# A change to a kernel

A Trainium2 kernel in raw Bass. Each change is traced through the code before it is run; then its result is given, and at the end why.

## The inputs

From the reference program:

~~~python
kernel_name = 'mk_vit_tower_cls_d1_tok_img768_r4_acf3f7'
~~~

The reference program's inputs, by name, type and shape:

~~~text
x: float32 [64, 3, 224, 224]
cls_tok: float32 [1, 1, 192]
L0_tok_ln_gamma: float32 [3840]
L0_tok_ln_beta: float32 [3840]
L0_tok_W: float32 [3840, 192]
L0_tok_b: float32 [192]
L0_attn_W_qkv: float32 [192, 576]
L0_attn_b_qkv: float32 [576]
L0_attn_W_out: float32 [192, 192]
L0_attn_b_out: float32 [192]
L0_ffn_switch_w: float32 [192, 8]
L0_ffn_switch_b: float32 [8]
L0_ffn_w1: float32 [8, 192, 768]
L0_ffn_b1: float32 [8, 768]
L0_ffn_w2: float32 [8, 768, 192]
L0_ffn_b2: float32 [8, 192]
~~~

## The kernel

This version passes the check below. Parts that the changes do not touch are left out, as marked.

~~~python
from contextlib import ExitStack
import concourse.bass as bass
from concourse import mybir
F32, F16, U32 = mybir.dt.float32, mybir.dt.float16, mybir.dt.uint32
ALU, ACT, AX = mybir.AluOpType, mybir.ActivationFunctionType, mybir.AxisListType
P = 128
IMAGES, SIDE, PATCH, CH = 64, 14, 16, 3
PATCHES = SIDE * SIDE
TOK = PATCHES + 1
REST = PATCHES - P
D, HEADS, HD = 192, 12, 16
TERMS = PATCH * PATCH * CH * 5
FULL, EVEN = 97, 96
KP, KT, SHIFTS = 121, 8, 5
GT = 256
EXPERTS, FF = 8, 768
NTOK = IMAGES * TOK
CAP = int(1.25 * NTOK / EXPERTS)
REC = 196
EPS = 1e-5
SCALE = 64.0
NF = D + EXPERTS
W_SW, W_V = 2 * D, 2 * D + EXPERTS
NW = 3 * D + EXPERTS
REST2 = REST + 2
FAR = float(1 << 22)
PT = 2 * P
PAIRS = (NTOK + EXPERTS * (PT - 1)) // PT
REGION = (NTOK // P + 3) * P
# ... lines 30 to 40 stand in the diff
        name, n = s if isinstance(s, tuple) else (s, 1)
# ... lines 42 to 50 stand in the diff
def starts(s):
    return isinstance(s, int) and s < 0
class Sems:
# ... lines 54 to 59 left out
def wait(eng, sem, value):
    if not (isinstance(value, int) and value <= 0):
        eng.wait_ge(sem, value)
def build(nc, xt, wraw, graw, braw, tokb, cls, wqkv, bqkv, wout, bout, wsw, bsw, w1, b1, w2, b2, consts, consts3, out):
    ctx = ExitStack()
    with ctx:
        sb = lambda name, shape, dt=F32: area.enter_context(nc.sbuf_tensor(name, shape, dt))
        area = ctx
        S = Sems(nc, ctx)
        hp = nc.dram_tensor("hp", (IMAGES * PATCHES, D), F32).ap()
        cst = sb("cst", [P, N_CONST])
        ident = cst[:, C_ID:C_ID + P]
# ... lines 72 to 78 stand in the diff
        xsq = sb("xsq", [KP, KT, GT])
        xss = sb("xss", [KP, GT])
        wr = sb("wr", [KP, KT, SHIFTS, D])
# ... lines 82 to 84 left out
        wfs = sb("wfs", [KP, 2, KT, D + 1], F16)
        xs = sb("xs", [KP, 2, KT, GT], F16)
        brow = sb("brow", [P, D])
        brow0 = sb("brow0", [P, D])
        xst = sb("xst", [P, 2, 4, 2])
# ... lines 90 to 96 stand in the diff
        t1 = sb("t1", [P, 2, 4, 256], F16)
        t2 = sb("t2", [P, 2, 256])
        trih = sb("trih", [P, P], F16)
# ... lines 100 to 117 left out
        kms = sb("kms", [P, 2, 6, 256], F16)
        qt = sb("qt", [P, 6, 256], F16)
        q2t = sb("q2t", [P, 6, 256], F16)
        va = sb("va", [P, 2, 2, HEADS, 32])
        pt = sb("pt", [P, 2, HEADS, TOK])
# ... lines 123 to 129 left out
        code = sb("code", [P, 2, 2])
        oh = sb("oh", [P, 2, 2, EXPERTS], F16)
        cum = sb("cum", [P, 2, 2, EXPERTS], F16)
# ... lines 133 to 142 stand in the diff
        early.close()
        area = ctx
        c3 = sb("c3", [P, N_CONST3])
# ... lines 146 to 151 stand in the diff
        sel = sb("sel", [P, P])
        vals = sb("vals", [P, 4, PAIRS])
# ... lines 154 to 166 stand in the diff
        hh = sb("hh", [P, 2, FT * PT], F16)
# ... lines 168 to 183 stand in the diff
        def run_images(eng, step, prepare=None):
            for s in range(-1, 7):
                step(s, s % 2, s // 2)
                if s < 0 and prepare is not None:
                    prepare()
            with eng.Fori(0, (IMAGES - 8) // 2) as i:
                step(2 * i + 7, 1, i + 3)
                step(2 * i + 8, 0, i + 4)
            for s in range(IMAGES - 1, IMAGES + 4):
# ... lines 193 to 203 left out
        def _(sp):
# ... lines 205 to 219 left out
            for at, c, n, w, b in ((0, 0, 2 * D, wqkv, bqkv), (W_V, 2 * D, D, wqkv, bqkv), (W_SW, 0, EXPERTS, wsw, None)):
                sp.dma_start(wstage[:, 0, at:at + n], w[0:P, c:c + n]).then_inc(S["ws_in"], 16)
# ... lines 222 to 257 left out
        def _(pool):
# ... lines 259 to 272 left out
            def step(s, p, half):
                (a, b, m, c, d), (on_a, on_b, on_m, on_c, on_d) = images_of(s)
                def pixels_low():
                    if embeds(s):
                        pool.wait_ge(S["xs_hi"], s + 2)
                        wait(pool, S["embed"], 4 * (s + 1))
                        at = slice(KT // 2, KT)
# ... lines 280 to 341 left out
                def rotated_low(t):
                    if on_b:
                        pool.wait_ge(S["qk_hi"], 2 * b + t + 1)
                        src = qk[:, t, :].rearrange("p (w h r) -> p w h r", w=2, r=HD)
# ... lines 346 to 360 left out
                        pool.tensor_copy(pall[:, 0, :, bass.ds(d, 1)], rec[:, p, :, D + 2:D + 3]).then_inc(S["pall"], 1)
                        pool.tensor_copy(pall[:, 1, :, bass.ds(d, 1)], code[:, 1, :].unsqueeze(2)).then_inc(S["pall"], 1)
# ... lines 363 to 389 left out
        def _(act):
# ... lines 391 to 395 left out
            def embedding_high():
                for k in range(2):
                    at = slice(KT // 2 * k, KT // 2 * (k + 1))
# ... lines 399 to 406 left out
            def step(s, p, half):
# ... lines 408 to 480 left out
                def again(t):
# ... lines 482 to 521 left out
        def _(pe):
# ... lines 523 to 525 left out
            def bias(k):
                pe.wait_ge(S[f"w_in{k}"], 16)
                for n in range(SHIFTS):
                    rows = KP if n == 0 else FULL
                    last = pe.matmul(ps[:, 4, 0:D], gb[0:rows, 1, k, n:n + 1].broadcast_to([rows, P]), wr[0:rows, k, n, :],
# ... lines 531 to 542 left out
            def weights():
                pe.wait_ge(S["ws_in"], 16 * 13)
                for k in range(2):
                    o, at = ps[:, k, 0:NW // 2], slice(NW // 2 * k, NW // 2 * (k + 1))
# ... lines 547 to 575 left out
            def step(s, p, half):
# ... lines 577 to 677 left out
                def maxima(u):
                    if on_m:
                        pe.wait_ge(S["q_cp"], 2 * m + (1 if u < 3 else 2))
                        wait(pe, S["s_max"], 6 * m + u)
                        for q in range(2):
                            for i in range(2):
                                r = slice(64 * i, 64 * i + 64)
                                last = pe.matmul(ps[:, i, q * TOK:(q + 1) * TOK], qt[r, u, q * P:(q + 1) * P], kms[r, p, u, 0:TOK], start=True, stop=True)
# ... lines 686 to 696 left out
                def arrive():
                    if on_a:
# ... lines 699 to 701 left out
                        for t, n in enumerate((P, REST2)):
                            for c, src in enumerate((s1[0:n, t, 0, 0:P], s1[0:n, t, 1, 0:P], s1[0:n, t, 1, P:256], s1[0:n, t, 0, P:256])):
                                last = pe.transpose(half6[:, c, t * P:t * P + n], src, idh[0:n, 0:n])
                        last.then_inc(S["t1_ps"], 1)
                def prefix():
                    if on_d:
# ... lines 708 to 712 left out
                        for t in range(2):
                            o = ps[:, 4, 256 + t * EXPERTS:256 + (t + 1) * EXPERTS]
                            pe.matmul(o, trih[:, :], oh[:, p, t, :], start=True, stop=False)
                            last = pe.matmul(o, oneh[:, :], cum[:, p, t, :], start=False, stop=True)
# ... lines 717 to 754 left out
        def _(dve):
# ... lines 756 to 778 left out
            for k in range(2):
                at = slice(KT // 2 * k, KT // 2 * (k + 1))
                dve.scalar_tensor_tensor(out=wf[:, at, 0:D], in0=ps[0:KP, 7, 0:D].unsqueeze(1).broadcast_to([KP, KT // 2, D]),
                                         scalar=cst[0:KP, C_CENTRE:C_CENTRE + 1], in1=wf[:, at, 0:D], op0=ALU.mult, op1=ALU.add).then_inc(S["prep"], 1)
            for k in range(2):
                at = slice(KT // 2 * k, KT // 2 * (k + 1))
# ... lines 785 to 795 left out
            def weights():
                for n in range(2):
                    at = slice(NW // 2 * n, NW // 2 * (n + 1))
# ... lines 799 to 816 left out
            class Norm:
                def __init__(self, x, i, n, name):
                    self.x, self.i, self.n, self.name = x, i, n, name
                def sums(self):
# ... lines 821 to 827 left out
            def step(s, p, half):
# ... lines 829 to 834 left out
                def pixels_low():
                    if embeds(s) and not starts(s):
                        dve.wait_ge(S["xs_hi"], s + 2)
                        wait(dve, S["embed"], 4 * (s + 1) - 1)
                        at = slice(0, KT // 2)
# ... lines 840 to 893 left out
                def sums(u):
# ... lines 895 to 963 left out
                def added():
                    if on_d:
# ... lines 966 to 968 left out
                        two = ps[:, 5, 0:2 * NF].rearrange("p (t d) -> p t d", t=2)
# ... lines 970 to 1023 left out
        def early_done(eng):
            eng.wait_ge(S["early"], 4)
# ... lines 1026 to 1032 left out
            for s in range(8 + 8 * whole, PAIRS + 4):
                step(s, s % 2, s % 8, s // 8)
        def within(s, back):
# ... lines 1036 to 1063 stand in the diff
            for q in range(2):
                sp.wait_ge(S[f"sc_done{q}"], 16 * IMAGES)
            sp.wait_ge(S["plan"], PLAN["tails"])
            for e in range(EXPERTS):
                end = sp.value_load(tails[0:1, e:e + 1], min_val=0, max_val=DUMMY - PT)
                for t in range(2):
                    sp.dma_start(records[bass.ds(end + t * P, P), :], padrec[:, :]).then_inc(S["tail_out"], 16)
            for e in range(2, EXPERTS):
# ... lines 1072 to 1078 stand in the diff
                    wait(sp, S[f"y_out{r}"], 32 * q)
                    sp.dma_start(xr[:, r, :, :], records[bass.ds(row, PT), :].rearrange("(t p) c -> p t c", p=P)).then_inc(S[f"x4_in{r}"], 16)
            run_tiles(sp, step)
            for r in range(8):
# ... lines 1083 to 1146 stand in the diff
                    carried(pool)
                    for t in range(2):
                        pool.indirect_dma_start(out, bass.IndirectOffsetOnAxis(ap=xr[:, o, t, REC - 1:REC].bitcast(U32), axis=0), orow[:, p, t, :],
                                                None, bounds_check=NTOK - 1, oob_is_err=False).then_inc(S[f"y_out{o}"], 16)
# ... lines 1151 to 1167 stand in the diff
                def gelu(i):
                    act.wait_ge(S["h_ps"], 3 * (s - 2) + 1 + i)
                    wait(act, S["hl"], 3 * (s - 3))
                    act.activation(hf[:, p, 2 * PT * i:2 * PT * (i + 1)], ps[:, 1 + 3 * p + i, :], ACT.Gelu).then_inc(S["hf"], 1)
                def high(i):
                    act.wait_ge(S["hf"], 3 * (s - 2) + 1 + i)
                    wait(act, S["y_ps"], s - 3)
                    act.activation(hh[:, p, 2 * PT * i:2 * PT * (i + 1)], hf[:, p, 2 * PT * i:2 * PT * (i + 1)], ACT.Copy).then_inc(S["hh"], 1)
                if within(s, 2):
                    gelu(0)
                    high(0)
# ... lines 1179 to 1186 stand in the diff
                if within(s, 1):
                    act.wait_ge(S["t4_ps"], s)
                    wait(act, S["h_ps"], 3 * (s - 2))
                    act.activation(xt4[:, 1 - p, :, :], ps[:, 0, :].bitcast(F16).rearrange("p (c n) -> p c n", c=4), ACT.Copy).then_inc(S["xt4"], 1)
                if within(s, 2):
                    gelu(2)
                    high(2)
            run_tiles(act, step)
        @block.tensor
# ... lines 1196 to 1207 stand in the diff
            total(ps[:, 3, 0:1], block_sum, cols["cnt"][:, :], "sums")
            pe.wait_ge(S["plan"], PLAN["ntile"])
            total(ps[:, 3, 1:2], c3[:, K_UPTO:K_UPTO + P], cols["ntile"][:, :], "sums")
            pe.wait_ge(S["plan"], PLAN["onef"])
            pe.wait_ge(S["plan"], PLAN["dn"])
# ... lines 1213 to 1218 stand in the diff
            pe.wait_ge(S["plan"], PLAN["g_cnt"])
            total(ps[:, 3, 2:3], block_sum, cols["cnt"][:, :], "sums")
            pe.wait_ge(S["plan"], PLAN["tied"])
# ... lines 1222 to 1247 stand in the diff
                    wait(pe, S["hf"], 3 * (s - 3))
                    for f in range(FT):
                        for i, (a, w) in enumerate(((0, 0), (0, 1), (1, 0), (2, 2), (3, 3))):
                            last = pe.matmul(ps[:, 1 + 3 * p + f // 2, (f % 2) * PT:(f % 2 + 1) * PT],
                                             w1s[:, bass.ds(e, 1), w * FF + f * P:w * FF + (f + 1) * P], xt4[:, p, a, :],
                                             start=(i == 0), stop=(i == 4))
                        if f % 2 == 1:
                            last.then_inc(S["h_ps"], 1)
                if within(s, 3):
                    e = expert["before"]
                    pe.wait_ge(S["hh"], 3 * (s - 2))
                    pe.wait_ge(S["hl"], 3 * (s - 2))
                    wait(pe, S["fin"], 2 * (s - 3))
                    for t in range(2):
                        y = ps[:, 7, t * D:(t + 1) * D]
                        pe.matmul(y, oneh[:, :], b2s[:, bass.ds(e, 1), :], start=True, stop=False)
                        for f in range(FT):
                            at = f * PT + t * P
                            for i, (a, w) in enumerate(((hh, 0), (hh, 1), (hl, 0))):
                                last = pe.matmul(y, a[:, 1 - p, at:at + P], w2s[:, bass.ds(e, 1), (2 * f + w) * D:(2 * f + w + 1) * D],
                                                 start=False, stop=(f == FT - 1 and i == 2))
                    last.then_inc(S["y_ps"], 1)
# ... lines 1270 to 1304 stand in the diff
            dve.wait_ge(S["sums"], SUMS["tail"])
            dve.tensor_tensor(tails[:, :], ps[:, 4, 0:EXPERTS], c3[:, K_TAIL:K_TAIL + EXPERTS], ALU.add).then_inc(S["plan"], 1)
            dve.wait_ge(S["plan"], PLAN["end"])
            dve.tensor_tensor(C["start"], C["end"], C["ntile"], ALU.subtract).then_inc(S["plan"], 1)
            dve.wait_ge(S["plan"], PLAN["start"])
            dve.tensor_scalar(ended[:, :], iota, C["end"], first, ALU.is_lt, ALU.mult).then_inc(S["plan"], 1)
            dve.scalar_tensor_tensor(out=C["vrow"], in0=C["start"], scalar=-float(PT), in1=c3[:, K_REGION:K_REGION + 1],
                                     op0=ALU.mult, op1=ALU.add).then_inc(S["plan"], 1)
            dve.wait_ge(S["plan"], PLAN["sel_a"])
            dve.scalar_tensor_tensor(out=sel[:, :], in0=iota, scalar=C["start"], in1=ended[:, :], op0=ALU.is_ge, op1=ALU.mult).then_inc(S["plan"], 1)
            dve.wait_ge(S["plan"], PLAN["sel"])
            dve.wait_ge(S["plan"], PLAN["vrow"])
# ... lines 1317 to 1322 stand in the diff
                count(pe_e[:, :], C["cand"], ALU.is_ge, "cnt", "count")
                dve.tensor_scalar(C["stepc"], C["stepc"], 0.5, None, ALU.mult).then_inc(S["halved"], 1)
                dve.wait_ge(S["halved"], 2 * n + 2)
                dve.wait_ge(S["lo"], n + 1)
                dve.tensor_scalar(C["below"], C["lo"], C["stepc"], None, ALU.add).then_inc(S["halved"], 1)
                if n == 1:
                    dve.wait_ge(S["sums"], SUMS["rows"])
                    dve.tensor_scalar(rowt[:, :], table[:, 0, :], float(DUMMY), None, ALU.add).then_inc(S["plan"], 1)
                    dve.tensor_copy(expt[:, :], table[:, 1, :]).then_inc(S["plan"], 1)
                dve.wait_ge(S["sum_ps"], n + 1)
                dve.scalar_tensor_tensor(out=took, in0=ps[:, 2, 0:1], scalar=float(CAP), in1=C["cand"], op0=ALU.is_ge, op1=ALU.mult).then_inc(S["took"], 1)
                dve.wait_ge(S["took"], n + 1)
                dve.wait_ge(S["halved"], 2 * n + 3)
                dve.scalar_tensor_tensor(out=C["cand"], in0=took, scalar=C["stepc"], in1=C["below"], op0=ALU.add, op1=ALU.max).then_inc(S["cand"], 1)
                dve.tensor_tensor(C["lo"], took, C["lo"], ALU.max).then_inc(S["lo"], 1)
# ... lines 1338 to 1347 stand in the diff
            dve.wait_ge(S["plan"], PLAN["room"])
            dve.tensor_tensor(C["lim"], C["room"], ps[:, 4, 8:9], ALU.subtract).then_inc(S["plan"], 1)
            dve.wait_ge(S["plan"], PLAN["lim"])
# ... lines 1351 to 1372 stand in the diff
                        dve.wait_ge(S[f"y_out{(r + 2) % 8}"], 32 * (q + 1 if r >= 6 else q))
# ... lines 1374 to 1400 stand in the diff
    import numpy as np
    c = np.zeros((P, N_CONST3), np.float32)
    e, k = np.arange(P) // 16, np.arange(P) % 16
    same = e[:, None] == e[None]
# ... lines 1405 to 1410 left out
    c[:, K_TAIL:K_TAIL + EXPERTS] = np.arange(EXPERTS) * REGION + np.arange(P)[:, None]
    c[:, K_FIRST] = k == 0
    c[:, K_CODE] = EXPERTS - e
# ... lines 1414 to 1419 stand in the diff
def kernel(x, cls_tok, L0_tok_ln_gamma, L0_tok_ln_beta, L0_tok_W, **others):
    import numpy as np
    import concourse.bacc as bacc
    from concourse.bass_utils import run_bass_kernel_spmd
    xt, wr, gr, br, mult = lay_out(np.asarray(x), np.asarray(L0_tok_ln_gamma), np.asarray(L0_tok_ln_beta), np.asarray(L0_tok_W))
# ... lines 1425 to 1428 left out
    given.update(c=constants(mult), c3=constants3())
# ... lines 1430 to 1438 left out
def layout():
# ... lines 1440 to 1447 left out
    rows, mult = [], np.zeros(KP, np.float32)
# ... lines 1449 to 1457 left out
def lay_out(x, ln_gamma, ln_beta, w):
    import numpy as np
    rows, mult = layout()
# ... lines 1461 to 1496 left out
~~~

## The check

Each version is built for the chip and then run in the instruction-level simulator with its race detector on. The run must end, and the outputs must be finite and agree with the reference within bounds. A version can fail by a data race, a semaphore race, a deadlock, NaN or inf, wrong values, a read of memory that it has not written, or a refusal by the build. The simulator fills memory that was never written with NaN and refuses most reads of bytes that still belong to an earlier tile.

## Change 1, to the kernel above

~~~diff
--- before.py
+++ after.py
@@ -30,11 +30,11 @@
 DUMMY = EXPERTS * REGION
 CHUNK = NTOK // 16
 FT = FF // P
-STEPS = 29
+STEPS, POWERS = 23, 5
 C_ID, C_TRI, C_COS, C_SIN, C_MULT, C_TOKN, C_VALID, C_FAR, C_SLOT, C_IOTA, C_SQUARE, C_CENTRE = 0, 128, 256, 1024, 1792, 1793, 1795, 1797, 1799, 1807, 1815, 1816
 N_CONST = 1817
 K_BLOCK, K_BEFORE, K_UPTO, K_IOTA, K_IOTA256, K_SEL, K_TAIL = 0, 128, 256, 384, 512, 640, 648
-K_FIRST, K_CODE, K_REGION, K_EXPERT, K_PAD, N_CONST3 = 656, 657, 658, 659, 660, 661
+K_FIRST, K_CODE, K_REGION, K_EXPERT, K_PAD, K_POWER, N_CONST3 = 656, 657, 658, 659, 660, 661, 666
 def after(*steps):
     done, total = {}, 0
     for s in steps:
@@ -42,9 +42,10 @@
         total += n
         done[name] = total
     return done
-PLAN = after("onef", "one788", "pe_e", "n_cnt", "n_e", "ntile", "dn", "end", "tails", "start", "sel_a", "vrow", "sel", ("vals", 2), ("rows", 2),
+PLAN = after(("again", 2), "onef", ("pe_e", 2), "b1_lo", "n_cnt", ("power0", 2), "n_e", "ntile", "dn", "power2", "end", "tails", "start", "sel_a", "vrow", "sel", ("vals", 2), ("power4", 2), "flags",
+             ("rows", 2),
              "g_cnt", "tie", "tied", "room", "lim", "cut_cnt", "val_lo", "cut", "vals_all", "tables")
-SUMS = after("n", "end", "tail", "rows", "g", "before", "cut", "table")
+SUMS = after("n", "end", "tail", "rows", "powers", "g", "before", "cut", "table")
 PREP = after("wz", "ones", "near", "std1", "idh", "trih", "code", "mult", *[(f"fold{k}", SHIFTS - 1) for k in range(KT)], "centre0", "centre1", "low0", "low1",
              "brow", "ps7", ("wcent", 4), ("wot", 2), "wst1", "wst3", "wst3b", ("wfold", 2))
 PREP_PS = after("gs", "bw", ("wsum", 2), ("wo_turn", 2), ("wo_sw", 2))
@@ -72,7 +73,9 @@
         idh = sb("idh", [P, P], F16)
         oneh = sb("oneh", [P, P], F16)
         pall = sb("pall", [P, 2, 2, IMAGES])
-        prow = sb("prow", [IMAGES, 2, TOK])
+        rec = sb("rec", [P, 2, 2, REC])
+        idx = sb("idx", [P, 2, 2], U32)
+        again = sb("again", [P, 2, 2, 4, P])
         ps = ctx.enter_context(nc.psum_tensor("ps", [P, 8, 512], F32))
         area = early = ctx.enter_context(ExitStack())
         xb = sb("xb", [KP, 2, KT, GT])
@@ -90,7 +93,6 @@
         mhalf = sb("mhalf", [P, 2])
         hx = sb("hx", [P, 2, 2, D])
         hr = sb("hr", [P, 2, 2, D])
-        rec = sb("rec", [P, 2, 2, REC])
         wstage = sb("wstage", [P, 3, NW])
         wst = sb("wst", [P, 4, NW], F16)
         s1 = sb("s1", [P, 2, 2, 256], F16)
@@ -133,10 +135,9 @@
         sl = sb("sl", [P, 2, EXPERTS])
         sl2 = sb("sl2", [P, 2, EXPERTS])
         slot = sb("slot", [P, 2])
-        idx = sb("idx", [P, 2, 2], U32)
         tokn = sb("tokn", [P, 2])
         records = nc.dram_tensor("records", (DUMMY + PT, REC), F32).ap()
-        pflat = nc.dram_tensor("pflat", (2, IMAGES, TOK), F32).ap()
+        bflat = nc.dram_tensor("bflat", (2, EXPERTS * FF), F16).ap()
         half6 = ps[:, 6, :].bitcast(F16).rearrange("p (s c) -> p s c", c=256)
         half7 = ps[:, 7, :].bitcast(F16).rearrange("p (s c) -> p s c", c=256)
         full7 = ps[:, 7, :].rearrange("p (s c) -> p s c", c=256)
@@ -146,6 +147,8 @@
         onef = sb("onef", [P, P])
         cols = {n: sb(n, [P, 1]) for n in ("cnt", "n_e", "ntile", "end", "start", "vrow", "lo", "stepc", "cand", "below", "room", "lim", "cutc")}
         dn = sb("dn", [P, EXPERTS])
+        powers = sb("powers", [P, POWERS])
+        flags = sb("flags", [P, POWERS])
         tails = sb("tails", [P, EXPERTS], U32)
         padrec = sb("padrec", [P, REC])
         ended = sb("ended", [P, P])
@@ -154,13 +157,15 @@
         rowt = sb("rowt", [P, PAIRS], U32)
         expt = sb("expt", [P, PAIRS], U32)
         tct = sb("tct", [P, 2, PAIRS])
-        f1 = sb("f1", [P, 2, 3, FF])
+        f1 = sb("f1", [P, 2, 2, FF])
+        b1c = sb("b1c", [P, EXPERTS * FF // P])
+        b1s = sb("b1s", [P, 2, EXPERTS * FF // P], F16)
         f2 = sb("f2", [P, 2, FT, D])
         fb2 = sb("fb2", [P, EXPERTS, D])
         w1s = sb("w1s", [P, EXPERTS, 4 * FF], F16)
         w2s = sb("w2s", [P, EXPERTS, FT * 2 * D], F16)
         b2s = sb("b2s", [P, EXPERTS, D], F16)
-        xn4 = sb("xn4", [P, 2, 2, D])
+        xn4 = sb("xn4", [P, 4, 2, D])
         st4 = sb("st4", [P, 2, 2, 2, 256], F16)
         xt4 = sb("xt4", [P, 2, 4, PT], F16)
         hf = sb("hf", [P, 2, FT * PT])
@@ -168,16 +173,13 @@
         hl = sb("hl", [P, 2, FT * PT], F16)
         small = sb("small", [P, 2, 12])
         keepp = sb("keepp", [P, 4, 2, 2])
+        xr = sb("xr", [P, 8, 2, REC])
         area = counting = ctx.enter_context(ExitStack())
-        eb = sb("eb", [P, 2, CHUNK])
         pe_e = sb("pe_e", [P, CHUNK])
         scr = sb("scr", [P, CHUNK])
-        tie = sb("tie", [P, CHUNK])
         tied = sb("tied", [P, CHUNK])
-        one788 = sb("one788", [P, CHUNK])
         counting.close()
         area = ctx
-        xr = sb("xr", [P, 8, 2, REC])
         base = sb("base", [P, 4, 2, D])
         orow = sb("orow", [P, 2, 2, D])
         block = ctx.enter_context(nc.Block())
@@ -1036,28 +1038,27 @@
             return not isinstance(s, int) or 0 <= s - back < PAIRS
         @block.sync
         def _(sp):
-            sp.wait_ge(S["prow"], 6)
-            sp.dma_start(pflat.rearrange("a i n -> i a n"), prow[:, :, :]).then_inc(S["pf_out"], 16)
             early_done(sp)
             sp.dma_start(c3[:, :], consts3).then_inc(S["c3_in"], 16)
-            sp.wait_ge(S["pf_out"], 16)
-            for e in range(EXPERTS):
-                sp.dma_start(eb[16 * e:16 * e + 16, :, :], pflat.rearrange("a i n -> a (i n)").rearrange("a (c n) -> c a n", c=16)).then_inc(S["eb_in"], 16)
-            sp.wait_ge(S["f_zero"], 2)
-            for r in (0, 32):
-                sp.dma_start(fb2[r:r + 1, :, :], b2.rearrange("(a e) d -> a e d", a=1)).then_inc(S["b2_in"], 16)
+            sp.dma_start(b1c[:, :], b1.rearrange("e (a n) -> (e a) n", a=16)).then_inc(S["c3_in"], 16)
             def weights(e):
                 q = e % 2
-                wait(sp, S["f_hi"], 4 * (e - 1))
-                wait(sp, S["f_lo"], 4 * (e - 1))
+                wait(sp, S["f_hi"], 3 * (e - 1))
+                wait(sp, S["f_lo"], 3 * (e - 1))
                 sp.dma_start(f1[:, q, 0, :], w1[e, 0:P, :]).then_inc(S[f"f_in{q}"], 16)
                 for r in (0, 64):
                     sp.dma_start(f1[r:r + 64, q, 1, :], w1[e, P:D, :]).then_inc(S[f"f_in{q}"], 16)
-                for r in (64, 96):
-                    sp.dma_start(f1[r:r + 1, q, 2, :], b1[e:e + 1, :]).then_inc(S[f"f_in{q}"], 16)
                 sp.dma_start(f2[:, q, :, :], w2[e].rearrange("(f p) d -> p f d", p=P)).then_inc(S[f"f_in{q}"], 16)
             weights(0)
             weights(1)
+            sp.wait_ge(S["plan"], PLAN["b1_lo"])
+            sp.dma_start(bflat.rearrange("s (p n) -> p s n", p=P), b1s[:, :, :]).then_inc(S["b1_out"], 16)
+            sp.wait_ge(S["f_zero"], 3)
+            for r in (0, 32):
+                sp.dma_start(fb2[r:r + 1, :, :], b2.rearrange("(a e) d -> a e d", a=1)).then_inc(S["b2_in"], 16)
+            sp.wait_ge(S["b1_out"], 16)
+            for i, r in enumerate((64, 96)):
+                sp.dma_start(w1s[r:r + 1, :, 3 * FF:4 * FF], bflat[i:i + 1, :].rearrange("a (e n) -> a e n", e=EXPERTS)).then_inc(S["b1_back"], 16)
             sp.wait_ge(S["padrec"], 1)
             for t in range(2):
                 sp.dma_start(records[DUMMY + t * P:DUMMY + (t + 1) * P, :], padrec[:, :]).then_inc(S["pad_out"], 16)
@@ -1072,7 +1073,7 @@
                 weights(e)
             sp.wait_ge(S["tail_out"], 32 * EXPERTS)
             sp.wait_ge(S["pad_out"], 32)
-            sp.wait_ge(S["plan"], PLAN["cut_cnt"])
+            sp.wait_ge(S["plan"], PLAN["rows"])
             def step(s, p, r, q):
                 if within(s, 0):
                     row = sp.value_load(rowt[0:1, bass.ds(s, 1)], min_val=0, max_val=DUMMY)
@@ -1083,64 +1084,60 @@
                 sp.wait_ge(S[f"y_out{r}"], 32 * len(range(r, PAIRS, 8)))
         @block.gpsimd
         def _(pool):
-            for q in range(2):
-                pool.wait_ge(S[f"sc_done{q}"], 16 * IMAGES)
             pool.drain().then_inc(S["early"], 1)
             early_done(pool)
-            for a in (f1[:, 0, 2, :], f1[:, 1, 2, :]):
-                pool.memset(a, 0.0).then_inc(S["f_zero1"], 1)
+            pool.memset(padrec[:, :], 0.0).then_inc(S["f_zero"], 1)
             pool.memset(fb2[:, :, :], 0.0).then_inc(S["f_zero"], 1)
-            pool.wait_ge(S["f_zero1"], 2)
-            pool.wait_ge(S["f_zero"], 1)
-            pool.memset(padrec[:, :], 0.0).then_inc(S["f_zero"], 1)
+            pool.wait_ge(S["f_zero"], 2)
+            pool.memset(w1s[64:P, :, 3 * FF:4 * FF], 0.0).then_inc(S["f_zero"], 1)
+            pool.wait_ge(S["f_zero"], 3)
             pool.memset(st4[:, :, :, :, :], 0.0).then_inc(S["st4_zero"], 1)
-            pool.wait_ge(S["f_zero"], 2)
             pool.wait_ge(S["st4_zero"], 1)
             pool.memset(st4[:, :, :, 0, D:256:32].rearrange("p a t c -> p (a t) c"), 1.0).then_inc(S["st4"], 1)
-            pool.wait_ge(S["c3_in"], 16)
+            pool.wait_ge(S["c3_in"], 32)
             pool.tensor_copy(padrec[:, REC - 1:REC].bitcast(U32), c3[:, K_PAD:K_PAD + 1]).then_inc(S["padrec"], 1)
             def lows(e):
                 q = e % 2
-                pool.wait_ge(S["f_hi"], 4 * (e + 1))
+                pool.wait_ge(S["f_hi"], 3 * (e + 1))
                 hi1, hi2 = w1s[:, e, :], w2s[:, e, :].rearrange("p (f s d) -> p f s d", f=FT, s=2)
                 pool.tensor_tensor(hi1[:, FF:2 * FF], f1[:, q, 0, :], hi1[:, 0:FF], ALU.subtract).then_inc(S["f_lo"], 1)
-                pool.wait_ge(S["f_lo"], 4 * e + 1)
+                pool.wait_ge(S["f_lo"], 3 * e + 1)
                 pool.tensor_tensor(hi1[0:64, 3 * FF:4 * FF], f1[0:64, q, 1, :], hi1[0:64, 2 * FF:3 * FF], ALU.subtract).then_inc(S["f_lo"], 1)
-                pool.wait_ge(S["f_lo"], 4 * e + 2)
-                pool.tensor_tensor(hi1[96:P, 3 * FF:4 * FF], f1[96:P, q, 2, :], hi1[96:P, 3 * FF:4 * FF], ALU.subtract).then_inc(S["f_lo"], 1)
-                pool.wait_ge(S["f_lo"], 4 * e + 3)
+                pool.wait_ge(S["f_lo"], 3 * e + 2)
                 pool.tensor_tensor(hi2[:, :, 1, :], f2[:, q, :, :], hi2[:, :, 0, :], ALU.subtract).then_inc(S["f_lo"], 1)
+            pool.wait_ge(S["padrec"], 1)
+            lows(0)
             pool.wait_ge(S["b2_hi"], 1)
-            pool.wait_ge(S["padrec"], 1)
+            pool.wait_ge(S["f_lo"], 3)
             pool.tensor_tensor(b2s[32:64, :, :], fb2[32:64, :, :], b2s[32:64, :, :], ALU.subtract).then_inc(S["b2_lo"], 1)
             pool.wait_ge(S["b2_lo"], 1)
-            lows(0)
             for e in range(1, EXPERTS):
                 lows(e)
             pool.wait_ge(S["plan"], PLAN["tables"])
             def step(s, p, r, q):
-                if within(s, 0):
+                if within(s, 3):
+                    o = (r + 5) % 8
                     two = lambda i: small[:, p, 2 * i:2 * i + 2]
-                    prob, number = xr[:, r, :, D + 2], xr[:, r, :, REC - 1].bitcast(U32)
+                    prob, number = xr[:, o, :, D + 2], xr[:, o, :, REC - 1].bitcast(U32)
                     threshold, last = small[:, p, 0:1], small[:, p, 1:2]
-                    pool.wait_ge(S[f"x4_in{r}"], 16 * (q + 1))
+                    pool.wait_ge(S[f"x4_in{o}"], 16 * (q + 1 if r >= 3 else q))
                     carried(pool)
-                    pool.tensor_copy(two(0), tct[:, :, bass.ds(s, 1)].rearrange("p a n -> p (a n)")).then_inc(S["kept"], 1)
+                    pool.tensor_copy(two(0), tct[:, :, bass.ds(s - 3, 1)].rearrange("p a n -> p (a n)")).then_inc(S["kept"], 1)
                     pool.tensor_copy(two(1), number).then_inc(S["kept"], 1)
-                    pool.wait_ge(S["kept"], 9 * s + 2)
+                    pool.wait_ge(S["kept"], 9 * (s - 3) + 2)
                     carried(pool)
                     pool.tensor_scalar(two(2), prob, threshold, None, ALU.is_equal).then_inc(S["kept"], 1)
                     pool.tensor_scalar(two(3), two(1), last, None, ALU.is_le).then_inc(S["kept"], 1)
                     pool.tensor_scalar(two(4), prob, threshold, None, ALU.is_gt).then_inc(S["kept"], 1)
-                    pool.wait_ge(S["kept"], 9 * s + 4)
+                    pool.wait_ge(S["kept"], 9 * (s - 3) + 4)
                     pool.tensor_tensor(two(5), two(2), two(3), ALU.mult).then_inc(S["kept"], 1)
-                    pool.wait_ge(S["kept"], 9 * s + 6)
+                    pool.wait_ge(S["kept"], 9 * (s - 3) + 6)
                     pool.tensor_tensor(two(1), two(4), two(5), ALU.add).then_inc(S["kept"], 1)
-                    pool.wait_ge(S["kept"], 9 * s + 7)
-                    wait(pool, S["fin"], 2 * (s - 3))
-                    pool.tensor_tensor(keepp[:, r % 4, 0, :], two(1), prob, ALU.mult).then_inc(S["kept"], 1)
-                    pool.wait_ge(S["kept"], 9 * s + 8)
-                    pool.tensor_tensor(keepp[:, r % 4, 1, :], prob, keepp[:, r % 4, 0, :], ALU.subtract).then_inc(S["kept"], 1)
+                    pool.wait_ge(S["kept"], 9 * (s - 3) + 7)
+                    wait(pool, S["fin"], 2 * (s - 6))
+                    pool.tensor_tensor(keepp[:, (r + 1) % 4, 0, :], two(1), prob, ALU.mult).then_inc(S["kept"], 1)
+                    pool.wait_ge(S["kept"], 9 * (s - 3) + 8)
+                    pool.tensor_tensor(keepp[:, (r + 1) % 4, 1, :], prob, keepp[:, (r + 1) % 4, 0, :], ALU.subtract).then_inc(S["kept"], 1)
                 if within(s, 4):
                     o = (r + 4) % 8
                     pool.wait_ge(S["fin"], 2 * (s - 3))
@@ -1151,17 +1148,26 @@
             run_tiles(pool, step)
         @block.scalar
         def _(act):
+            act.wait_ge(S["pall"], 2 * IMAGES)
+            for t in range(2):
+                act.activation(again[:, 1, t, :, :].rearrange("p i (e c) -> p i e c", e=EXPERTS),
+                               pall[:, 1, t, :].rearrange("p (c i) -> p i c", i=4).unsqueeze(2).broadcast_to([P, 4, EXPERTS, 16]), ACT.Copy).then_inc(S["prob"], 1)
             act.drain().then_inc(S["early"], 1)
             early_done(act)
-            act.wait_ge(S["b2_in"], 32)
-            act.activation(b2s[:, :, :], fb2[:, :, :], ACT.Copy).then_inc(S["b2_hi"], 1)
+            for h in range(2):
+                act.wait_ge(S["pt_ps"], 2 * h + 2)
+                act.activation(tied[:, 2 * TOK * h:2 * TOK * (h + 1)], ps[:, h, 0:2 * TOK], ACT.Copy).then_inc(S["prob"], 1)
+            act.wait_ge(S["c3_in"], 32)
+            act.activation(b1s[:, 0, :], b1c[:, :], ACT.Copy).then_inc(S["prob"], 1)
             for e in range(EXPERTS):
                 q = e % 2
-                act.wait_ge(S[f"f_in{q}"], 96 * (e // 2 + 1))
+                if e == 1:
+                    act.wait_ge(S["b2_in"], 32)
+                    act.activation(b2s[:, :, :], fb2[:, :, :], ACT.Copy).then_inc(S["b2_hi"], 1)
+                act.wait_ge(S[f"f_in{q}"], 64 * (e // 2 + 1))
                 hi1, hi2 = w1s[:, e, :], w2s[:, e, :].rearrange("p (f s d) -> p f s d", f=FT, s=2)
                 act.activation(hi1[:, 0:FF], f1[:, q, 0, :], ACT.Copy).then_inc(S["f_hi"], 1)
                 act.activation(hi1[:, 2 * FF:3 * FF], f1[:, q, 1, :], ACT.Copy).then_inc(S["f_hi"], 1)
-                act.activation(hi1[64:P, 3 * FF:4 * FF], f1[64:P, q, 2, :], ACT.Copy).then_inc(S["f_hi"], 1)
                 act.activation(hi2[:, :, 0, :], f2[:, q, :, :], ACT.Copy).then_inc(S["f_hi"], 1)
             act.wait_ge(S["st4"], 1)
             def step(s, p, r, q):
@@ -1179,8 +1185,8 @@
                 if within(s, 0):
                     act.wait_ge(S["xn4"], 2 * (s + 1))
                     wait(act, S["t4_ps"], s - 1)
-                    act.activation(st4[:, p, :, 0, 0:D], xn4[:, p, :, :], ACT.Copy).then_inc(S["x_hi"], 1)
-                    act.activation(st4[:, p, :, 1, D:256], xn4[:, p, :, P:D], ACT.Copy).then_inc(S["x_hi"], 1)
+                    act.activation(st4[:, p, :, 0, 0:D], xn4[:, r % 4, :, :], ACT.Copy).then_inc(S["x_hi"], 1)
+                    act.activation(st4[:, p, :, 1, D:256], xn4[:, r % 4, :, P:D], ACT.Copy).then_inc(S["x_hi"], 1)
                 if within(s, 2):
                     gelu(1)
                     high(1)
@@ -1196,12 +1202,17 @@
         def _(pe):
             pe.wait_ge(S["pall"], 2 * IMAGES)
             pe.wait_ge(S["route"], 12 * IMAGES)
+            pe.drain().then_inc(S["early"], 1)
             for a in range(2):
-                for t in range(2):
-                    pe.transpose(ps[0:IMAGES, a, t * P:(t + 1) * P], pall[:, a, t, :], ident).then_inc(S["pt_ps"], 1)
-            pe.drain().then_inc(S["early"], 1)
+                for i in range(4):
+                    row = ps[:, 6 * a + i // 2, TOK * (i % 2):TOK * (i % 2 + 1)]
+                    of = lambda t, n: again[0:n, a, t, i, :]
+                    pe.wait_ge(S["prob" if a else "plan"], 2)
+                    pe.matmul(row[:, 1:1 + P], of(0, P), ident, start=True, stop=True)
+                    pe.matmul(row[:, 1 + P:TOK], of(1, REST), ident[0:REST, 0:REST], start=True, stop=True)
+                    pe.matmul(row[:, 0:1], of(1, REST + 1), ident[0:REST + 1, REST:REST + 1], start=True, stop=True).then_inc(S["pt_ps"], 1)
             early_done(pe)
-            pe.wait_ge(S["c3_in"], 16)
+            pe.wait_ge(S["c3_in"], 32)
             total = lambda o, w, x, name: pe.matmul(o, w, x, start=True, stop=True).then_inc(S[name], 1)
             block_sum = c3[:, K_BLOCK:K_BLOCK + P]
             pe.wait_ge(S["plan"], PLAN["n_cnt"])
@@ -1213,6 +1224,8 @@
             total(ps[:, 4, 0:EXPERTS], onef[:, :], dn[:, :], "sums")
             pe.wait_ge(S["plan"], PLAN["vals"])
             total(ps[:, 5, 0:2 * PAIRS], onef[:, :], vals[:, 0:2, :].rearrange("p a n -> p (a n)"), "sums")
+            pe.wait_ge(S["plan"], PLAN["power4"])
+            total(ps[:, 4, 9:9 + POWERS], block_sum, powers[:, :], "sums")
             for n in range(STEPS):
                 pe.wait_ge(S["count"], n + 1)
                 total(ps[:, 2, 0:1], block_sum, cols["cnt"][:, :], "sum_ps")
@@ -1222,26 +1235,30 @@
             total(ps[:, 4, 8:9], c3[:, K_BEFORE:K_BEFORE + P], tied[:, CHUNK - 1:CHUNK], "sums")
             pe.wait_ge(S["plan"], PLAN["cut_cnt"])
             total(ps[:, 3, 3:4], block_sum, cols["cutc"][:, :], "sums")
+            expert = {}
+            def turned(s, p):
+                pe.wait_ge(S["x_lo"], s)
+                pe.wait_ge(S["x_hi"], 2 * s)
+                wait(pe, S["xt4"], s - 1)
+                o = ps[:, 0, :].bitcast(F16).rearrange("p (c n) -> p c n", c=4)
+                for t in range(2):
+                    a = st4[:, 1 - p, t, :, :]
+                    for c, src in enumerate((a[:, 0, 0:P], a[:, 1, 0:P], a[:, 1, P:256], a[:, 0, P:256])):
+                        last = pe.transpose(o[:, c, t * P:(t + 1) * P], src, idh[:, :])
+                last.then_inc(S["t4_ps"], 1)
+            turned(1, 1)
             pe.wait_ge(S["plan"], PLAN["vals_all"])
             total(ps[:, 5, 2 * PAIRS:4 * PAIRS], onef[:, :], vals[:, 2:4, :].rearrange("p a n -> p (a n)"), "sums")
-            pe.wait_ge(S["plan"], PLAN["tables"])
-            pe.wait_ge(S["f_hi"], 4 * EXPERTS)
-            pe.wait_ge(S["f_lo"], 4 * EXPERTS)
+            pe.wait_ge(S["plan"], PLAN["rows"])
+            pe.wait_ge(S["f_hi"], 3 * EXPERTS)
+            pe.wait_ge(S["f_lo"], 3 * EXPERTS)
+            pe.wait_ge(S["b1_back"], 32)
             pe.wait_ge(S["b2_lo"], 1)
-            expert = {}
             def step(s, p, r, q):
                 load = lambda n: pe.value_load(expt[0:1, bass.ds(n, 1)], min_val=0, max_val=EXPERTS - 1)
                 expert["before"] = load(s - 3) if r == 0 and within(s, 3) else expert.get("last")
-                if within(s, 1):
-                    pe.wait_ge(S["x_lo"], s)
-                    pe.wait_ge(S["x_hi"], 2 * s)
-                    wait(pe, S["xt4"], s - 1)
-                    o = ps[:, 0, :].bitcast(F16).rearrange("p (c n) -> p c n", c=4)
-                    for t in range(2):
-                        a = st4[:, 1 - p, t, :, :]
-                        for c, src in enumerate((a[:, 0, 0:P], a[:, 1, 0:P], a[:, 1, P:256], a[:, 0, P:256])):
-                            last = pe.transpose(o[:, c, t * P:(t + 1) * P], src, idh[:, :])
-                    last.then_inc(S["t4_ps"], 1)
+                if within(s, 1) and not (isinstance(s, int) and s == 1):
+                    turned(s, p)
                 if within(s, 2):
                     e = expert["last"] = load(s - 2)
                     pe.wait_ge(S["xt4"], s - 1)
@@ -1270,35 +1287,54 @@
             run_tiles(pe, step)
         @block.vector
         def _(dve):
-            for a in range(2):
-                for n, (to, at, length) in enumerate(((1, 0, P), (1 + P, P, REST), (0, P + REST, 1))):
-                    dve.wait_ge(S["pt_ps"], 2 * a + 2)
-                    dve.tensor_copy(prow[:, a, to:to + length], ps[0:IMAGES, a, at:at + length]).then_inc(S["prow"], 1)
+            dve.wait_ge(S["pall"], 2 * IMAGES)
+            for t in range(2):
+                dve.tensor_copy(again[:, 0, t, :, :].rearrange("p i (e c) -> p i e c", e=EXPERTS),
+                                pall[:, 0, t, :].rearrange("p (c i) -> p i c", i=4).unsqueeze(2).broadcast_to([P, 4, EXPERTS, 16])).then_inc(S["plan"], 1)
             dve.drain().then_inc(S["early"], 1)
             early_done(dve)
             dve.memset(onef[:, :], 1.0).then_inc(S["plan"], 1)
-            dve.memset(one788[:, :], 1.0).then_inc(S["plan"], 1)
-            dve.memset(cols["lo"][:, :], 0.0).then_inc(S["lo"], 1)
-            dve.memset(cols["stepc"][:, :], 1.0).then_inc(S["halved"], 1)
-            dve.memset(cols["cand"][:, :], 1.0).then_inc(S["cand"], 1)
             C = {n: c[:, :] for n, c in cols.items()}
             took = ps[:, 6, 0:1]
+            def normed(s, p, r, q):
+                x = xr[:, r, :, :]
+                dve.wait_ge(S[f"x4_in{r}"], 16 * (q + 1))
+                wait(dve, S["x_hi"], 2 * (s - 3))
+                wait(dve, S["x_lo"], s - 3)
+                for t in range(2):
+                    dve.tensor_scalar(xn4[:, r % 4, t, :], x[:, t, 0:D], x[:, t, D:D + 1], x[:, t, D + 1:D + 2], ALU.subtract, ALU.mult).then_inc(S["xn4"], 1)
+            def remainder(s, p, r=None):
+                r = s if r is None else r
+                dve.wait_ge(S["x_hi"], 2 * s + 1)
+                dve.wait_ge(S["xn4"], 2 * (s + 1))
+                wait(dve, S["t4_ps"], s - 1)
+                dve.tensor_tensor(st4[:, p, :, 1, 0:D], xn4[:, r % 4, :, :], st4[:, p, :, 0, 0:D], ALU.subtract).then_inc(S["x_lo"], 1)
             first = c3[:, K_FIRST:K_FIRST + 1]
             iota, iota256 = c3[:, K_IOTA:K_IOTA + P], c3[:, K_IOTA256:K_IOTA256 + P]
-            dve.wait_ge(S["c3_in"], 16)
-            dve.wait_ge(S["eb_in"], 16 * EXPERTS)
-            dve.scalar_tensor_tensor(out=pe_e[:, :], in0=eb[:, 1, :], scalar=c3[:, K_CODE:K_CODE + 1], in1=eb[:, 0, :],
-                                     op0=ALU.is_equal, op1=ALU.mult).then_inc(S["plan"], 1)
+            dve.wait_ge(S["c3_in"], 32)
+            for h in range(2):
+                at = slice(2 * TOK * h, 2 * TOK * (h + 1))
+                dve.wait_ge(S["pt_ps"], 6 + 2 * h)
+                dve.wait_ge(S["prob"], h + 3)
+                dve.scalar_tensor_tensor(out=pe_e[:, at], in0=ps[:, 6 + h, 0:2 * TOK], scalar=c3[:, K_CODE:K_CODE + 1], in1=tied[:, at],
+                                         op0=ALU.is_equal, op1=ALU.mult).then_inc(S["plan"], 1)
+            dve.wait_ge(S["prob"], 5)
+            dve.tensor_tensor(b1s[:, 1, :], b1c[:, :], b1s[:, 0, :], ALU.subtract).then_inc(S["plan"], 1)
             dve.wait_ge(S["plan"], PLAN["pe_e"])
             def count(src, bound, op, acc, name, n=CHUNK):
                 dve.tensor_scalar(scr[:, 0:n], src, bound, None, op, ALU.add, accum_out=C[acc]).then_inc(S[name], 1)
+            def power(j):
+                dve.tensor_scalar(scr[:, :], pe_e[:, :], 2.0 ** (j - 4), None, ALU.is_ge, ALU.add, accum_out=powers[:, j:j + 1]).then_inc(S["plan"], 1)
             count(pe_e[:, :], 0.0, ALU.is_gt, "cnt", "plan")
+            power(0)
+            power(1)
             dve.wait_ge(S["sums"], SUMS["n"])
             dve.tensor_copy(C["n_e"], ps[:, 3, 0:1]).then_inc(S["plan"], 1)
             dve.wait_ge(S["plan"], PLAN["n_e"])
             dve.wait_ge(S["plan"], PLAN["n_cnt"])
             count(iota256, C["n_e"], ALU.is_lt, "ntile", "plan", P)
             dve.tensor_scalar(dn[:, :], c3[:, K_SEL:K_SEL + EXPERTS], C["n_e"], None, ALU.mult).then_inc(S["plan"], 1)
+            power(2)
             dve.wait_ge(S["sums"], SUMS["end"])
             dve.wait_ge(S["plan"], PLAN["ntile"])
             dve.tensor_copy(C["end"], ps[:, 3, 1:2]).then_inc(S["plan"], 1)
@@ -1317,6 +1353,16 @@
             dve.scalar_tensor_tensor(out=vals[:, 0, :], in0=iota256[:, 0:PAIRS], scalar=C["vrow"], in1=sel[:, 0:PAIRS],
                                      op0=ALU.add, op1=ALU.mult).then_inc(S["plan"], 1)
             dve.tensor_scalar(vals[:, 1, :], sel[:, 0:PAIRS], c3[:, K_EXPERT:K_EXPERT + 1], None, ALU.mult).then_inc(S["plan"], 1)
+            power(3)
+            power(4)
+            dve.wait_ge(S["sums"], SUMS["powers"])
+            dve.scalar_tensor_tensor(out=flags[:, :], in0=ps[:, 4, 9:9 + POWERS], scalar=float(CAP), in1=c3[:, K_POWER:K_POWER + POWERS],
+                                     op0=ALU.is_ge, op1=ALU.mult).then_inc(S["plan"], 1)
+            dve.wait_ge(S["plan"], PLAN["flags"])
+            dve.tensor_reduce(C["lo"], flags[:, :], AX.X, ALU.add).then_inc(S["lo"], 1)
+            dve.wait_ge(S["lo"], 1)
+            dve.tensor_scalar(C["cand"], C["lo"], 1.5, None, ALU.mult).then_inc(S["cand"], 1)
+            dve.tensor_scalar(C["stepc"], C["lo"], 0.5, None, ALU.mult).then_inc(S["halved"], 1)
             table = ps[:, 5, 0:4 * PAIRS].rearrange("p (a n) -> p a n", a=4)
             for n in range(STEPS):
                 dve.wait_ge(S["cand"], n + 1)
@@ -1338,10 +1384,11 @@
             dve.wait_ge(S["lo"], STEPS + 1)
             dve.wait_ge(S["count"], STEPS)
             count(pe_e[:, :], C["lo"], ALU.is_gt, "cnt", "plan")
-            dve.tensor_scalar(tie[:, :], pe_e[:, :], C["lo"], None, ALU.is_equal).then_inc(S["plan"], 1)
+            dve.tensor_scalar(scr[:, :], pe_e[:, :], C["lo"], None, ALU.is_equal).then_inc(S["plan"], 1)
             dve.wait_ge(S["plan"], PLAN["tie"])
-            dve.wait_ge(S["plan"], PLAN["one788"])
-            dve.tensor_tensor_scan(tied[:, :], one788[:, :], tie[:, :], 0.0, ALU.mult, ALU.add).then_inc(S["plan"], 1)
+            dve.tensor_tensor_scan(tied[:, :], onef[:, 0:1].broadcast_to([P, CHUNK]), scr[:, :], 0.0, ALU.mult, ALU.add).then_inc(S["plan"], 1)
+            dve.wait_ge(S["st4"], 1)
+            normed(0, 0, 0, 0)
             dve.wait_ge(S["sums"], SUMS["g"])
             dve.tensor_scalar(C["room"], ps[:, 3, 2:3], -1.0, float(CAP), ALU.mult, ALU.add).then_inc(S["plan"], 1)
             dve.wait_ge(S["sums"], SUMS["before"])
@@ -1351,22 +1398,24 @@
             dve.wait_ge(S["plan"], PLAN["tied"])
             dve.wait_ge(S["plan"], PLAN["g_cnt"])
             count(tied[:, :], C["lim"], ALU.is_lt, "cutc", "plan")
+            remainder(0, 0)
+            normed(1, 1, 1, 0)
             dve.tensor_scalar(vals[:, 2, :], sel[:, 0:PAIRS], C["lo"], None, ALU.mult).then_inc(S["plan"], 1)
             dve.wait_ge(S["sums"], SUMS["cut"])
             dve.wait_ge(S["plan"], PLAN["cut_cnt"])
             dve.tensor_copy(C["cutc"], ps[:, 3, 3:4]).then_inc(S["plan"], 1)
             dve.wait_ge(S["plan"], PLAN["cut"])
             dve.tensor_scalar(vals[:, 3, :], sel[:, 0:PAIRS], C["cutc"], None, ALU.mult).then_inc(S["plan"], 1)
+            remainder(1, 1)
             dve.wait_ge(S["sums"], SUMS["table"])
             dve.tensor_copy(tct[:, :, :], table[:, 2:4, :]).then_inc(S["plan"], 1)
-            dve.wait_ge(S["st4"], 1)
             def step(s, p, r, q):
                 def low(i):
                     dve.wait_ge(S["hh"], 3 * (s - 2) + 1 + i)
                     wait(dve, S["y_ps"], s - 3)
                     c = slice(2 * PT * i, 2 * PT * (i + 1))
                     dve.tensor_tensor(hl[:, p, c], hf[:, p, c], hh[:, p, c], ALU.subtract).then_inc(S["hl"], 1)
-                x = xr[:, r, :, :]
+                ahead = isinstance(s, int) and s < 2
                 if within(s, 4):
                     dve.wait_ge(S["y_ps"], s - 3)
                     if not isinstance(s, int) or s >= 6:
@@ -1374,27 +1423,20 @@
                     for t in range(2):
                         dve.scalar_tensor_tensor(out=orow[:, p, t, :], in0=ps[:, 7, t * D:(t + 1) * D], scalar=keepp[:, r % 4, 0, t:t + 1],
                                                  in1=base[:, r % 4, t, :], op0=ALU.mult, op1=ALU.add).then_inc(S["fin"], 1)
-                if within(s, 0):
-                    dve.wait_ge(S[f"x4_in{r}"], 16 * (q + 1))
-                    wait(dve, S["x_hi"], 2 * (s - 1))
-                    wait(dve, S["x_lo"], s - 1)
-                    for t in range(2):
-                        dve.tensor_scalar(xn4[:, p, t, :], x[:, t, 0:D], x[:, t, D:D + 1], x[:, t, D + 1:D + 2], ALU.subtract, ALU.mult).then_inc(S["xn4"], 1)
+                if within(s, 0) and not ahead:
+                    normed(s, p, r, q)
                 if within(s, 2):
                     low(0)
                     low(1)
-                if within(s, 0):
-                    dve.wait_ge(S["x_hi"], 2 * s + 1)
-                    dve.wait_ge(S["xn4"], 2 * (s + 1))
-                    wait(dve, S["t4_ps"], s - 1)
-                    dve.tensor_tensor(st4[:, p, :, 1, 0:D], xn4[:, p, :, :], st4[:, p, :, 0, 0:D], ALU.subtract).then_inc(S["x_lo"], 1)
+                if within(s, 0) and not ahead:
+                    remainder(s, p, r)
                 if within(s, 2):
                     low(2)
-                if within(s, 0):
-                    dve.wait_ge(S["kept"], 9 * s + 9)
-                    dve.wait_ge(S["xn4"], 2 * (s + 1))
+                if within(s, 3):
+                    x = xr[:, (r + 5) % 8, :, :]
+                    dve.wait_ge(S["kept"], 9 * (s - 3) + 9)
                     for t in range(2):
-                        dve.scalar_tensor_tensor(out=base[:, r % 4, t, :], in0=xn4[:, p, t, :], scalar=keepp[:, r % 4, 1, t:t + 1], in1=x[:, t, 0:D],
+                        dve.scalar_tensor_tensor(out=base[:, (r + 1) % 4, t, :], in0=xn4[:, (r + 1) % 4, t, :], scalar=keepp[:, (r + 1) % 4, 1, t:t + 1], in1=x[:, t, 0:D],
                                                  op0=ALU.mult, op1=ALU.add)
             run_tiles(dve, step)
 def constants3():
@@ -1414,6 +1456,7 @@
     c[:, K_REGION] = e * REGION - DUMMY
     c[:, K_EXPERT] = e
     c[:, K_PAD] = FAR
+    c[:, K_POWER:K_POWER + POWERS] = [1 / 16, 1 / 16, 1 / 8, 1 / 4, 1 / 2]
     return c
 _OTHERS = ("L0_tok_b", "cls_tok", "L0_attn_W_qkv", "L0_attn_b_qkv", "L0_attn_W_out", "L0_attn_b_out", "L0_ffn_switch_w",
            "L0_ffn_switch_b", "L0_ffn_w1", "L0_ffn_b1", "L0_ffn_w2", "L0_ffn_b2")
~~~

### Trace

1. Hunks in order.
- Constants: STEPS 29→23, POWERS=5, K_POWER, N_CONST3=666; PLAN and SUMS relabelled.
- Buffers: `rec`, `idx`, `again` become persistent and `prow` goes; `pflat`→`bflat`; `powers`, `flags`, `b1c`, `b1s` are new; `f1` shrinks, `xn4` has 4 slots, `xr` leaves the counting overlay; `eb`, `tie`, `one788` go.
- sp: the `pflat` round trip goes and b1 goes through `bflat` into `w1s` rows 64 and 96. Counts per expert are 3 and 64.
- pool: the `sc_done` waits go, memsets are reordered, and the keep work moves to tile s-3.
- act: fills `again[:,1]`, `tied`, `b1s`; `xn4` is indexed by r%4.
- PE: twelve small matmuls per array into banks 0, 1, 6, 7; a `powers` total; `turned(1, 1)` early.
- DVE: fills `again[:,0]`, computes powers, seeds `lo`, `cand`, `stepc`, runs tiles 0 and 1 ahead, writes `base` at s-3.

2. Layout. Image 4c+i goes to `again[p, i, e, c]`, so output partition 16e+c holds images 4c..4c+3, each of 197 columns. `ident[0:69, 68:69]` selects row 68 of t=1 for column 0, the old class position. Two images take 394 of a bank's 512 columns. CHUNK=788=4·197, so `pe_e` has its former contents.

3. Counters. `pt_ps` reaches 2 and 4 for banks 0 and 1, then 6 and 8 for 6 and 7; act waits 2h+2 and DVE waits 6+2h, which match. `prob` runs 2, 3, 4, 5; DVE waits 3, 4, 5. PLAN: again 2, onef 3, pe_e 5, b1_lo 6, n_cnt 7, power0 9, n_e 10, ntile 11, dn 12, power2 13, end 14, in the order DVE issues. SUMS puts "powers" after "rows", as PE does.

4. Do banks 6 and 7 meet an earlier reader? Array a=1 starts after `S["prob"]` ≥ 2, which act posts at its image program's end, and after `S["plan"]` ≥ 2 from DVE. GpSimd has no PSUM port. These two waits close it.

5. Bias path. 8·768/128=48 columns, and flat index p·48+n equals e·768+a·48+n. Row 64 gets the high part, row 96 the low. `f_zero` ≥ 3 covers the memset of `w1s[64:P]`; the pool's lows write rows 0:64 there. PE waits `b1_back` ≥ 32. Sound.

6. Could sp, act and pool block each other? `b2_in` needs b1_lo, which needs `prob` 5, posted before act's expert loop. The pool needs `b2_hi` only after `lows(0)`, and act posts it at e=1 before needing anything from that pool step. `weights(7)` needs 18 and 18, reached from experts 0..5. DVE's `normed(0)` needs sp's first tile, which needs "rows" only, posted at n=1. `remainder(1, 1)` needs `x_hi` 3 from act's step 1, before act's wait on `t4_ps` 1. No cycle.

7. Does the scatter into `records` still precede the pad write? The pool no longer waits `sc_done` before `early`. `rec` and `idx` survive because they are persistent. Real slots lie below DUMMY; where unused lanes are sent is in left-out lines, so this stays open.

8. Threshold search. The flags sum to the largest of 1/16..1 that at least CAP tokens reach, or to 0. With lo=2^-k, cand=1.5lo and stepc=0.5lo halved, 23 trips reach the last mantissa bit. With lo=0, cand and stepc stay 0 and the result is 0, so all are kept. Values are right if operands are read fresh.

9. Are they ordered? The old `stepc` memset lay far ahead of the loop, and later DVE increments were waited on in between. The new lines are:
`dve.tensor_scalar(C["cand"], C["lo"], 1.5, ...).then_inc(S["cand"], 1)`
`dve.tensor_scalar(C["stepc"], C["lo"], 0.5, ...).then_inc(S["halved"], 1)`
then at n=0 `dve.wait_ge(S["cand"], n + 1)`, `count(...)`, and `dve.tensor_scalar(C["stepc"], C["stepc"], 0.5, ...)`. The wait is for cand=1, posted by the instruction before the `stepc` write. `halved` ≥ 1 is waited nowhere before this read; the first wait, `2 * n + 2`=2, comes after it. So a DVE write to `stepc` and a DVE read of it have no semaphore between them. The Trainium skill's VectorE page says the DRAIN does not make a same-engine read-after-write safe. It also says one intervening DVE op removed the stale value in its measurements, and `count` is such an op. Yet that is a measurement, not a completion signal, and the kernel waits for such pairs elsewhere, as with `S["lo"], 1` just above. At n ≥ 1 the trip before waited `2 * n + 3`, so only n=0 is exposed.

10. Is `base` in the same position? The write for tile t is now at the end of DVE step t+3, without an increment. Step t+4 begins with `dve.wait_ge(S["y_ps"], s - 3)`=t+1 and, for larger s, a `y_out` wait, then reads `base[:, r % 4, t, :]`, slot t%4. `y_ps` t+1 depends on `hl` ≥ 3(t+1), posted in DVE step t+2, before the write. `y_out` concerns older tiles. At t=0: write in step 3, read in step 4, with `y_ps` 1 resting on step 2. At t=10: write in step 13, read in step 14, `y_ps` 11 resting on step 12. Previously the write sat in step t, so that same `hl` covered it. Nothing covers it now, again with one other DVE op between each write and its read.

11. Slots otherwise. `keepp[(r + 1) % 4]` is slot (s-3)%4, last used by tile s-7, and `fin` ≥ 2(s-6) covers it. `xn4` of tile s-3 is read, in program order, before `normed` of tile s+1 overwrites it on the same engine; no wait between the two covers the read. `xr` slot (r+5)%8 is reloaded only after `y_out`. `scr` is rewritten by consecutive `power` calls on one engine, write after write, without a reader of the scratch values.

12. Space: persistent buffers grow by about 9.8 KB, partly offset by `f1`; the totals cannot be formed from the printed lines.

13. Weighing: counters, layout and arithmetic hold. Two same-engine read-after-writes lost their cover: `stepc` at n=0, met first, and `base` on every tile. The forecast is a data race at `stepc`; the doubt is that one op stands between each pair, which the detector might accept.

Verdict before the run: it fails with a data race (chance of passing: 32 in 100).

### Result

The version failed with a data race.

~~~text
RaceCondition: Single-core race (core 0)
WRITE(scr) without proper synchronization with prior op WRITE(scr) which is DVE instruction #3264, but this WRITE is only synchronized with DVE instructions through #3262.
Prior Instruction I-13942 : DVE TensorScalarPtr wait:S[plan]>=5 out=[dt.float32@scr_set:[[788, 128], [1, 788]], dt.float32@cnt_set:[[1, 128], [1, 1]]] in=[dt.float32@pe_e_set:[[788, 128], [1, 788]], 0] op0=AluOpType.is_gt reverse0=False op1=AluOpType.add reverse1=False apply_transpose=False is_tensor_scalar_addr=False is_scalar_tensor_tensor=False is_tensor_tensor_scan=False negate_second_output=False  update:S[plan]++1
Current Instruction I-13943 : DVE TensorScalarPtr out=[dt.float32@scr_set:[[788, 128], [1, 788]], dt.float32@powers_set:[[5, 128], [1, 1]]] in=[dt.float32@pe_e_set:[[788, 128], [1, 788]], 0.0625] op0=AluOpType.is_ge reverse0=False op1=AluOpType.add reverse1=False apply_transpose=False is_tensor_scalar_addr=False is_scalar_tensor_tensor=False is_tensor_tensor_scan=False negate_second_output=False  update:S[plan]++1
~~~

## Trying a fix

The message sets `count(pe_e[:, :], 0.0, ALU.is_gt, "cnt", "plan")`, DVE #3264, against `power(0)` (0.0625 = 2.0 ** -4). Both write all of `scr`, and the second carries no wait; DVE is synchronized only through #3262. Step 11 saw such consecutive writes and passed them as harmless. The change added the `power` calls. Each needs a wait for the previous `scr` writer: `plan` 7, 8, 11, 19 and 22 for the five. A wait keeps the one scratch buffer, where a second would cost space. The same slip stands where `tie` was folded into `scr`, directly behind the `g_cnt` count. Steps 9 and 10 name two related gaps: `stepc` at n=0, and `base`, written at the end of step s and read in step s+1. `halved` 1 closes the first; `base` needs an increment and a wait of its own.

~~~diff
--- before.py
+++ after.py
@@ -1324,9 +1324,10 @@
             def count(src, bound, op, acc, name, n=CHUNK):
                 dve.tensor_scalar(scr[:, 0:n], src, bound, None, op, ALU.add, accum_out=C[acc]).then_inc(S[name], 1)
-            def power(j):
+            def power(j, done):
+                dve.wait_ge(S["plan"], done)
                 dve.tensor_scalar(scr[:, :], pe_e[:, :], 2.0 ** (j - 4), None, ALU.is_ge, ALU.add, accum_out=powers[:, j:j + 1]).then_inc(S["plan"], 1)
             count(pe_e[:, :], 0.0, ALU.is_gt, "cnt", "plan")
-            power(0)
-            power(1)
+            power(0, PLAN["n_cnt"])
+            power(1, PLAN["n_cnt"] + 1)
             dve.wait_ge(S["sums"], SUMS["n"])
             dve.tensor_copy(C["n_e"], ps[:, 3, 0:1]).then_inc(S["plan"], 1)
@@ -1335,5 +1336,5 @@
             count(iota256, C["n_e"], ALU.is_lt, "ntile", "plan", P)
             dve.tensor_scalar(dn[:, :], c3[:, K_SEL:K_SEL + EXPERTS], C["n_e"], None, ALU.mult).then_inc(S["plan"], 1)
-            power(2)
+            power(2, PLAN["ntile"])
             dve.wait_ge(S["sums"], SUMS["end"])
             dve.wait_ge(S["plan"], PLAN["ntile"])
@@ -1354,6 +1355,6 @@
                                      op0=ALU.add, op1=ALU.mult).then_inc(S["plan"], 1)
             dve.tensor_scalar(vals[:, 1, :], sel[:, 0:PAIRS], c3[:, K_EXPERT:K_EXPERT + 1], None, ALU.mult).then_inc(S["plan"], 1)
-            power(3)
-            power(4)
+            power(3, PLAN["sel"])
+            power(4, PLAN["vals"] + 1)
             dve.wait_ge(S["sums"], SUMS["powers"])
             dve.scalar_tensor_tensor(out=flags[:, :], in0=ps[:, 4, 9:9 + POWERS], scalar=float(CAP), in1=c3[:, K_POWER:K_POWER + POWERS],
@@ -1364,4 +1365,5 @@
             dve.tensor_scalar(C["cand"], C["lo"], 1.5, None, ALU.mult).then_inc(S["cand"], 1)
             dve.tensor_scalar(C["stepc"], C["lo"], 0.5, None, ALU.mult).then_inc(S["halved"], 1)
+            dve.wait_ge(S["halved"], 1)
             table = ps[:, 5, 0:4 * PAIRS].rearrange("p (a n) -> p a n", a=4)
             for n in range(STEPS):
@@ -1385,4 +1387,5 @@
             dve.wait_ge(S["count"], STEPS)
             count(pe_e[:, :], C["lo"], ALU.is_gt, "cnt", "plan")
+            dve.wait_ge(S["plan"], PLAN["g_cnt"])
             dve.tensor_scalar(scr[:, :], pe_e[:, :], C["lo"], None, ALU.is_equal).then_inc(S["plan"], 1)
             dve.wait_ge(S["plan"], PLAN["tie"])
@@ -1419,4 +1422,5 @@
                 if within(s, 4):
                     dve.wait_ge(S["y_ps"], s - 3)
+                    dve.wait_ge(S["base4"], 2 * (s - 3))
                     if not isinstance(s, int) or s >= 6:
                         dve.wait_ge(S[f"y_out{(r + 2) % 8}"], 32 * (q + 1 if r >= 6 else q))
@@ -1438,5 +1442,5 @@
                     for t in range(2):
                         dve.scalar_tensor_tensor(out=base[:, (r + 1) % 4, t, :], in0=xn4[:, (r + 1) % 4, t, :], scalar=keepp[:, (r + 1) % 4, 1, t:t + 1], in1=x[:, t, 0:D],
-                                                 op0=ALU.mult, op1=ALU.add)
+                                                 op0=ALU.mult, op1=ALU.add).then_inc(S["base4"], 1)
             run_tiles(dve, step)
 def constants3():
~~~

Every `scr` writer now waits for the one before it; the later counts already wait for `n_e`, `flags`, `sum_ps` or `tied`. All new waits count increments that DVE itself issued earlier, so none can block. `base4` stands at 2(s-3) when step s reads tile s-4, and it also orders the reuse of that tile's `xn4` slot. It adds one semaphore, while the change dropped several. Open risks are the pad write to `records`, space, and values not yet reached. Chance of passing: 72 in 100.

The patched version passed the check.

The run confirms that the message is gone and that the patched version passes (it was not run on a chip). The patch cures the fault. The `tie`, `halved` and `base4` hunks were not tested alone. Not each of the five calls needed a new wait: the `scr` writer before `power(3)` is `power(2)`, at `plan` 13, and the wait on 19 is redundant, since a printed wait for `sel` stands before it.

## Why change 1 failed

The message points to the rule: two DVE writes of the same bytes need a semaphore wait or an explicit drain between them, even on one queue. Before the change, `tie` had its own buffer and waits separated the counting passes.

Nothing reads `scr` in the reported pair. The Trainium skill's VectorE page calls the flush after each op no data-visibility fence. With no reader, the order probably does not matter on a chip there.

The trace in hindsight. The outcome was reached by a wrong cause: step 13 rests on `stepc` and `base`, while the reported pair is two `scr` writes.

Step 11 closed it falsely. "consecutive `power` calls on one engine, write after write, without a reader" gives no order; a semaphore wait or an explicit drain was needed, and the first pair is a `count` and then `power(0)`.

Step 13's "`stepc` at n=0, met first" is false: `power(0)` runs before `stepc` is written. Its "Two same-engine read-after-writes" also leaves out the `scr` writes.

Step 6's 'needs "rows" only' is false as written: before its first tile sp also goes through `weights(e)` for the later experts and waits for `tail_out` and `pad_out`. None of these needs `normed(0)`, so the answer "No cycle" stands.

Step 12's "about 9.8 KB" holds for the buffers that live through both phases: `rec` 3,136 + `idx` 16 + `again` 8,192 − `prow` 1,576 = 9,768 bytes per partition.

The suspicions in steps 9 and 10 are likely real to the checker (neither was run alone); the patched version adds `halved` and `base4` waits for them. Step 7 rested on left-out lines; its code is untouched in the patched version, which passed.

To carry over. When added DVE passes share one scratch output, check that before each write of it stands a semaphore wait or an explicit drain that covers the write before, even if nobody reads the scratch: this checker demands it of write after write on DVE.
